# A change to a kernel

A Trainium2 kernel in raw Bass for eight cores. Each change is traced through the code before it is run; then its result is given, and at the end why.

## The inputs

From the reference program:

~~~python
kernel_name = 'mk_seq_preln_d1_jaxref_2048_7141a3'
~~~

The reference program's inputs, by name, type and shape, before any split over the cores:

~~~text
L0_attn_x: float32 [1, 16384, 2048]
L0_attn_W: float32 [2048, 2048]
L0_attn_lam_logit: float32 [4]
L0_attn_eta: float32 [4]
L0_attn_gamma: float32 [2048]
L0_attn_beta: float32 [2048]
L0_ffn_SU_ug: float32 [2048]
L0_ffn_SU_dp: float32 [8192]
L0_ffn_Wscale_ug: float32 [16384]
L0_ffn_Wscale_dp: float32 [2048]
L0_ffn_W_up: float32 [8192, 2048]
L0_ffn_W_gate: float32 [8192, 2048]
L0_ffn_W_down: float32 [2048, 8192]
~~~

## The kernel

This version passes the check below. Parts that the changes do not touch are left out, as marked.

~~~python
import numpy as np
import contextlib
import concourse.bass as bass
import concourse.mybir as mybir
from concourse.bass_utils import run_bass_kernel_spmd
F32 = mybir.dt.float32
BF16 = mybir.dt.bfloat16
AF = mybir.ActivationFunctionType
ALU = mybir.AluOpType
NCORE = 8
T = 2048
D = 2048
J = 8192
TC = T // 128
DC = D // 128
JC = J // 128
PREV = (NCORE - 1) * TC
NX = PREV + TC
NB = D // 64
NS = 4 * JC
EPS = 1e-5
SCALE = 64.0
RING = 11
FAR = 5.0e5
WH0 = 32
def tile_order():
    tiles = []
    for j in range(TC):
        tiles.append(("O", j))
        tiles += [("P", 6 * j + p) for p in range(6)]
    return tiles + [("P", p) for p in range(6 * TC, PREV)]
XTILES = tile_order()
OWN_AT = [n for n, (kind, _) in enumerate(XTILES) if kind == "O"]
PREV_AT = [n for n, (kind, _) in enumerate(XTILES) if kind == "P"]
PERIOD = 7
Z_BY = [0, 0, 10, 20, 30, 40, 50, 58]
def slot_order():
    slots, visit_of = [], []
    visits = []
    def block(jcs, groups):
        first = len(visits)
        visits.extend(jcs)
        for g in groups:
            for i, jc in enumerate(jcs):
                slots.append((jc, g))
                visit_of.append(first + i)
    for jc in range(8):
        block([jc], [0])
    block([8, 9, 10, 11], [0, 1])
    block([12, 13, 14, 15], [0, 1, 2])
    block([0, 1], [1, 2, 3])
    for jc in range(2, 8):
        block([jc], [1, 2, 3])
    for jc in range(8, 12):
        block([jc], [2, 3])
        block([jc + 4], [3])
    for jc in range(16, JC):
        block([jc], [0, 1, 2, 3])
    return slots, visit_of, visits
SLOTS, VISIT_OF, VISITS = slot_order()
LAST_SLOT = [max(n for n, v in enumerate(VISIT_OF) if v == w) for w in range(len(VISITS))]
SLOT_OF = {s: n for n, s in enumerate(SLOTS)}
H_AT = {7: 7, 8: 13, 9: 19, 10: 26, 11: 40, 12: 44, 13: 57, 14: 63, 15: 70}
T_AT = {1: 23, 2: 61, 3: 99}
U_AT = {1: 31, 2: 69, 3: 107}
SQ_AT = {5: 6, 6: 12, 7: 19, 8: 31, 9: 34, 10: 38, 11: 56, 12: 70, 13: 73, 14: 77, 15: 94}
XH_AT = {5: 9, 6: 15, 7: 21, 8: 33, 9: 36, 10: 41, 11: 59, 12: 72, 13: 75, 14: 79, 15: 97}
def build_nc():
    nc = bass.Bass("TRN2", target_bir_lowering=False)
    xfull = nc.dram_tensor("xfull", [PREV * 128, D], F32, kind="ExternalInput")
    xown = nc.dram_tensor("xown", [T, D], F32, kind="ExternalInput")
    wzT = nc.dram_tensor("wzT", [D, D], F32, kind="ExternalInput")
    wug = nc.dram_tensor("wug", [2 * JC, 128, DC * 128], F32, kind="ExternalInput")
    wdn = nc.dram_tensor("wdn", [NB, 128, JC * 64], F32, kind="ExternalInput")
    cpain = nc.dram_tensor("cpain", [128, 10 + PREV], F32, kind="ExternalInput")
    cpbin = nc.dram_tensor("cpbin", [128, 385 + DC + 3 * JC], F32, kind="ExternalInput")
    cpcin = nc.dram_tensor("cpcin", [128, 256], BF16, kind="ExternalInput")
    exin = nc.dram_tensor("exin", [68, T], F32, kind="ExternalInput")
    gammain = nc.dram_tensor("gammain", [1, D], F32, kind="ExternalInput")
    betain = nc.dram_tensor("betain", [1, D], F32, kind="ExternalInput")
    wsdpin = nc.dram_tensor("wsdpin", [1, D], F32, kind="ExternalInput")
    yout = nc.dram_tensor("yout", [T, D], F32, kind="ExternalOutput")
    x2_dram = nc.dram_tensor("x2_dram", [T, D], F32, kind="Internal")
    v_dram = nc.dram_tensor("v_dram", [4, 128, JC, 512], BF16, kind="Internal")
    wdh_dram = nc.dram_tensor("wdh_dram", [NB, 128, JC, 64], BF16, kind="Internal")
    top = contextlib.ExitStack()
    def sem(name):
        return top.enter_context(nc.semaphore(name))
    def sb(name, shape, dt=F32):
        return top.enter_context(nc.sbuf_tensor(name, shape, dt))
    def ps(stack, name, shape, dt=F32):
        return stack.enter_context(nc.psum_tensor(name, shape, dt))
# ... lines 93 to 96 left out
    s_o = [sem("s_o0"), sem("s_o1")]
    s_gb = sem("s_gb")
    s_x = [sem(f"s_x{i}") for i in range(3)]
    s_x2st = [sem(f"s_x2st{i}") for i in range(3)]
    s_wc = [sem(f"s_wc{i}") for i in range(4)]
    s_wdn = sem("s_wdn")
    s_wdh = [sem("s_wdh0"), sem("s_wdh1")]
    s_vst = [sem(f"s_vst{i}") for i in range(4)]
# ... lines 105 to 113 left out
    pe_h = sem("pe_h")
    pe_ut = sem("pe_ut")
    pe_uh = sem("pe_uh")
    pe_gate = sem("pe_gate")
    pe_up = sem("pe_up")
# ... lines 119 to 128 left out
    dv_hbn = sem("dv_hbn")
    dv_hmv = sem("dv_hmv")
    dv_hg = sem("dv_hg")
    dv_x2 = sem("dv_x2")
    dv_ut = sem("dv_ut")
    dv_uh = sem("dv_uh")
    dv_bu = sem("dv_bu")
# ... lines 136 to 147 left out
    ac_h = sem("ac_h")
# ... lines 149 to 158 left out
    gp_xb = sem("gp_xb")
# ... lines 160 to 180 left out
    K = 1024
    arena = nc.sbuf_base + 4096
    def at(name, shape, dt, off):
        return nc.alloc_sbuf_tensor_at(name, shape, dt, offset=arena + off)
# ... lines 185 to 207 left out
    uT_s = at("uT_s", [128, DC * T], BF16, 0)
# ... lines 209 to 213 left out
    gam_b = at("gam_b", [128, D], F32, 112 * K)
    bet_b = at("bet_b", [128, D], F32, 120 * K)
    clm = at("clm", [68, D], BF16, 192 * K)
    ubf3 = at("ubf3", [128, DC * 512], BF16, 176 * K)
    win = at("win", [128, JC * 64], F32, 64 * K)
    wbp = at("wbp", [128, JC * 64], BF16, 80 * K)
    wbq = at("wbq", [128, JC * 64], BF16, 88 * K)
    wbf = [at(f"wbf{i}", [128, JC * 64], BF16, (96 + 8 * i) * K) for i in range(2)]
    who = [at(f"who{i}", [128, JC * 64], BF16, (112 + 8 * i) * K) for i in range(2)]
    wcb = [at(f"wcb{i}", [128, 2 * DC * 128], BF16, (128 + 8 * i) * K) for i in range(4)]
    wcb_3 = at("wcb_3", [128, 2 * DC * 128], BF16, 56 * K)
    vch = [at(f"vch{i}", [128, 512], BF16, (160 + i) * K) for i in range(4)]
    vch_0 = [at(f"vch_0{i}", [128, 512], BF16, (32 + i) * K) for i in range(4)]
    vb = [at(f"vb{i}", [128, JC * 512], BF16, (64 - 64 * i) * K) for i in range(2)]
# ... lines 228 to 241 left out
    pg = [bank[2], bank[4]]
    pu = [bank[3], bank[5]]
# ... lines 244 to 246 left out
    def u_bank(g, i):
        return (0, 1, 6, 7)[i % 4] if g == 0 else i % 2
    def u_of(g, c):
        return uT_s[:, (16 * g + c) * 512:(16 * g + c + 1) * 512]
    def xt(j):
        return xt14 if j == 14 else xt3[j % 3]
    def wcb_of(v):
        return wcb_3 if v == 3 else wcb[v % 4]
    def vch_of(n):
        return vch_0[n] if n < 4 else vch[n % 4]
    def hmv(j):
        return mv[:, 2 * j:2 * j + 2]
    def stat(name, j):
        col = 64 + 16 * ("sum", "ssq", "m2", "sqm", "var", "veps", "hrs", "xrs", "nb").index(name) + j
        return mv[:, col:col + 1]
    def wr_mov(i, k):
        return wr[i][:, :].rearrange("p (b c d) -> p b c d", b=8, c=4)[:, :, k, :]
    def wh_product(n, part):
        b, k = (n - 7 - WH0) // 5, (n - 7 - WH0) % 5
        return 8 * b + 2 * k + part if 0 <= b < NB and k < 4 else None
    def ut_done(g, p):
        return (16 * g + 2 * p - 6, 8) if g else (2 * (p // 2 + 1), 2 * ((p + 1) // 2))
    def uh_done(g, c):
        return (16 * g + c - 7, 8) if g else (c // 2 + 1, (c + 1) // 2)
    def pe_program(pe):
        def prev_sums(n):
            i = XTILES[n][1]
            pe.wait_ge(s_p[i % RING], 16 * (i // RING + 1))
            pe.wait_ge(gp_w4, i + 1)
            for c in range(DC):
                pe.matmul(pp[:, 4 * c:4 * c + 4], ring[i % RING][:, c * 128:(c + 1) * 128],
                          w8b[i % 8][:, 0:4], start=(i == 0 and c == 0), stop=False)
            pe.matmul(pp[:, 64:68], ones[:, :], w8b[i % 8][:, 4:8],
                      start=False, stop=(i == PREV - 1)).then_inc(pe_x, 1)
        def own_transposes(j, half):
            pe.wait_ge(ac_xb, j + 1)
            if 2 * j + half:
                pe.wait_ge(ac_xt, 2 * j + half)
            for c in range(8 * half, 8 * half + 8):
                ins = pe.transpose(pt[:, (c % 8) * 128:(c % 8 + 1) * 128],
                                   xb[:, c * 128:(c + 1) * 128], i128b_s)
            ins.then_inc(pe_xt, 1)
        def own_z(j, first, last):
            for i in range(first, last):
                q, c = i // DC, i % DC
                m = 4 * j + q
                if i == 0:
                    pe.wait_ge(ac_xt, 2 * j + 2)
                    pe.wait_ge(s_w, 16 * DC)
                if c == 0 and m >= 2:
                    pe.wait_ge(ac_z, m - 1)
                ins = pe.matmul(pz[m % 2][:, :], xnT[j % 2][:, c * 128:(c + 1) * 128],
                                wz[:, c * D + q * 512:c * D + (q + 1) * 512],
                                start=(c == 0), stop=(c == DC - 1))
                if c == DC - 1:
                    ins.then_inc(pe_z, 1)
        def own_state(j, s):
            pe.wait_ge(ac_z, 4 * j + s + 1)
            pe.matmul(pcl[s][0:68, :], clpad[:, 64 - 4 * j:132 - 4 * j],
                            z[j][:, s * 512:(s + 1) * 512], start=(j == 0), stop=False)
        pe.wait_ge(dv_step, 1)
        for n in range(NX):
            j, d = n // PERIOD, n % PERIOD
            if j < TC and d == 0:
                if j:
                    own_z(j - 1, Z_BY[6], Z_BY[7])
                continue
            prev_sums(n)
            if j == TC and d == 0:
                own_z(j - 1, Z_BY[6], 64)
            if j < TC and d == 1:
                if j == 0:
                    pe.wait_ge(s_const, 16 * 3)
                own_transposes(j, 0)
                if j:
                    own_z(j - 1, Z_BY[7], 64)
                own_transposes(j, 1)
            if j < TC and d >= 2:
                own_z(j, Z_BY[d - 1], Z_BY[d])
            if d == 2 and 1 <= j <= TC:
                if j == 1:
                    pe.wait_ge(dv_set, 1)
                for s in range(4):
                    own_state(j - 1, s)
        pe.wait_ge(dv_pp, 1)
        for s in range(4):
            for c in range(DC):
                ins = pe.matmul(pcl[s][0:68, :], pppad[:, c * 68:(c + 1) * 68],
# ... lines 335 to 337 left out
        def h_part(j, q):
            m = 4 * j + q
            if j == 0:
                pe.wait_ge(dv_clm, q + 1)
            if m >= 2:
                pe.wait_ge(ac_h, m - 1)
            if j == 5 and q < 2:
                uh_evacuated(uh_done(0, DC - 1))
            e = slice(q * 512, (q + 1) * 512)
            pe.matmul(ph[m % 2][:, :], bmat[:, :], z[j][:, e], start=True, stop=False)
            pe.matmul(ph[m % 2][:, :], amat[:, j * 128:(j + 1) * 128], clm[:, e],
                      start=False, stop=True).then_inc(pe_h, 1)
        def u_evacuated(done):
            for want, sm in zip(done, (ac_ut, dv_ut)):
                if want:
                    pe.wait_ge(sm, want)
        def uh_evacuated(done):
            for want, sm in zip(done, (ac_uh, dv_uh)):
                if want:
                    pe.wait_ge(sm, want)
        def u_transposes(g, p):
            pe.wait_ge(ac_xh, 4 * g + 4)
            if g == 0 and p in (2, 3):
                pe.wait_ge(ac_h, 20)
            if g and p < 2:
                uh_evacuated(uh_done(g - 1, DC - 2 + p))
            back = 2 if g else 4
            if p >= back:
                u_evacuated(ut_done(g, p - back))
            for c in (2 * p, 2 * p + 1):
                for t in range(4):
                    q = (c % 2) * 512 + t * 128
                    ins = pe.transpose(put[u_bank(g, p)][:, q:q + 128],
                                       xh[t][:, c * 128:(c + 1) * 128], i128b_s)
            ins.then_inc(pe_ut, 1)
        def u_hadamard(g, c):
            back = 2 if g else 4
            u_evacuated(ut_done(g, max(c // 2, 8 - back + c if c < back else 0)))
            if c >= back:
                uh_evacuated(uh_done(g, c - back))
            pe.matmul(bank[u_bank(g, c)][:, :], h128_s, u_of(g, c),
                      start=True, stop=True).then_inc(pe_uh, 1)
        for j in range(5):
            for q in range(4):
                h_part(j, q)
        for p in range(8):
            u_transposes(0, p)
        for c in range(DC):
            u_hadamard(0, c)
        for j in (5, 6):
            for q in range(4):
                h_part(j, q)
        def wh_matmul(n, part):
            m = wh_product(n, part)
            if m is None:
                return
            b, i = m // 8, m % 8
            pe.wait_ge(dv_wh, b + 1)
            if m >= 2:
                pe.wait_ge(ac_wh, m - 1)
            pe.matmul(pw[part][:, :], h128_s, wbf[b % 2][:, i * 512:(i + 1) * 512],
                      start=True, stop=True).then_inc(pe_wh, 1)
        def beside(n, quarter):
            k = 4 * n + quarter
            for j, first in H_AT.items():
                if first <= k < first + 4:
                    h_part(j, k - first)
            for g in (1, 2, 3):
                if T_AT[g] <= k < T_AT[g] + 8:
                    u_transposes(g, k - T_AT[g])
                if U_AT[g] <= k < U_AT[g] + 8:
                    u_hadamard(g, 2 * (k - U_AT[g]))
                    u_hadamard(g, 2 * (k - U_AT[g]) + 1)
            if quarter % 2:
                wh_matmul(n, quarter // 2)
        def ug_products(out, w, i, g, n, part, done):
            for c in range(DC):
                ins = pe.matmul(out[:, :], w[:, (16 * i + c) * 128:(16 * i + c + 1) * 128],
                                u_of(g, c), start=(c == 0), stop=(c == DC - 1))
                if c == 7:
                    beside(n, 2 * part)
            ins.then_inc(done, 1)
            beside(n, 2 * part + 1)
        for n, (jc, g) in enumerate(SLOTS):
            v = VISIT_OF[n]
            pe.wait_ge(s_wc[v % 4], 32 * (v // 4 + 1))
            pe.wait_ge(dv_bu, 8 * (g + 1))
            if n >= 2:
                pe.wait_ge(ac_sil, n - 1)
            ug_products(pg[n % 2], wcb_of(v), 1, g, n, 0, pe_gate)
            if n >= 2:
                pe.wait_ge(dv_v, n - 1)
            ug_products(pu[n % 2], wcb_of(v), 0, g, n, 1, pe_up)
        pe.wait_ge(ac_wh, 8 * NB)
        for grp in range(16):
            tb, dq = grp // 4, grp % 4
# ... lines 434 to 449 left out
    def dve_program(dv):
        steps = [0]
        def step(ins):
            steps[0] += 1
            ins.then_inc(dv_step, 1)
        def wait_step():
            dv.wait_ge(dv_step, steps[0])
        def weights_of_earlier():
            for k in range(4):
                dv.wait_ge(ac_ew, k + 1)
                e = ew[:, :].rearrange("p (i k) -> p i k", k=4)[:, :, k]
                dv.scalar_tensor_tensor(e, expo_s, FAR, e,
                                        ALU.is_lt, ALU.mult).then_inc(dv_ew, 1)
# ... lines 463 to 488 left out
        def aggregate(n):
            dv.wait_ge(dv_bn, n + 1)
            dv.bn_aggr(mv[:, 2 * n:2 * n + 2], bst[n % 3][:, :]).then_inc(dv_mv, 1)
# ... lines 492 to 521 left out
            dv.tensor_copy(clm[:, s * 512:(s + 1) * 512], pcl[s][0:68, :]).then_inc(dv_clm, 1)
        def u_butterfly(g, first, last):
            own = uT_s[:, g * 8192:(g + 1) * 8192].rearrange("p (c t) -> p c t", t=512)
            other = uT_s[:, (g + 1) * 8192:(g + 2) * 8192] if g < 3 else ubf3[:, :]
            tmp = other.rearrange("p (c t) -> p c t", t=512)
            for k in range(first, last):
                lvl, sub = k // 2, k % 2
                src, dst = (own, tmp) if lvl % 2 == 0 else (tmp, own)
                d = 1 << lvl
                lo, hi = [src.rearrange("p (a two d) t -> p a two d t", two=2, d=d)[:, :, i, :, :]
                          for i in range(2)]
                out = dst.rearrange("p (a two d) t -> p a two d t", two=2, d=d)[:, :, sub, :, :]
                if k == 0:
                    for want, sm in zip(uh_done(g, DC - 1), (ac_uh, dv_uh)):
                        dv.wait_ge(sm, want)
                    if g == 1:
                        for i in range(4):
                            dv.wait_ge(s_vst[i], 16)
                    if g == 2:
                        dv.wait_ge(s_x2st[2], 16 * 4)
                if sub == 0 and (g or k):
                    dv.wait_ge(dv_bu, 8 * g + k)
                (dv.tensor_sub if sub else dv.tensor_add)(out, lo, hi).then_inc(dv_bu, 1)
        def h_sums(j):
            for q in range(4):
                dv.wait_ge(ac_h, 4 * j + q + 1)
                ins = dv.bn_stats(bst[j % 2][:, 6 * q:6 * q + 6],
                                  hs[j % 2][:, q * 512:(q + 1) * 512])
            ins.then_inc(dv_hbn, 1)
            dv.wait_ge(dv_hbn, j + 1)
            dv.bn_aggr(hmv(j), bst[j % 2][:, :]).then_inc(dv_hmv, 1)
        def x2_of(j):
            if j == 0:
                dv.wait_ge(s_gb, 32)
            dv.wait_ge(dv_hmv, j + 1)
            dv.scalar_tensor_tensor(hs[j % 2][:, :], hs[j % 2][:, :], hmv(j)[:, 0:1],
                                    gam_b[:, :], ALU.subtract, ALU.mult).then_inc(dv_hg, 1)
            dv.wait_ge(gp_hrs, j + 1)
            dv.wait_ge(gp_xb, j + 1)
            dv.wait_ge(dv_hg, j + 1)
            dv.scalar_tensor_tensor(xt(j)[:, :], hs[j % 2][:, :], stat("hrs", j), xt(j)[:, :],
                                    ALU.mult, ALU.add, accum_out=stat("sum", j)).then_inc(dv_x2, 1)
        for j in range(5):
            h_sums(j)
            x2_of(j)
        for p in range(1, 8, 2):
            dv.wait_ge(pe_ut, p + 1)
            for c in (2 * p, 2 * p + 1):
                dv.tensor_scalar(u_of(0, c), put[u_bank(0, p)][:, (c % 2) * 512:(c % 2 + 1) * 512],
                                 suT[:, c:c + 1], None, ALU.mult).then_inc(dv_ut, 1)
        for c in range(1, DC, 2):
            dv.wait_ge(pe_uh, c + 1)
            dv.tensor_copy(u_of(0, c), bank[u_bank(0, c)][:, :]).then_inc(dv_uh, 1)
        u_butterfly(0, 0, 8)
        def halves(buf, dist):
            vv = buf[:, :].rearrange("p (g two q) -> p g two q", two=2, q=dist * 64)
            return vv[:, :, 0, :], vv[:, :, 1, :]
# ... lines 579 to 602 left out
        def v_of(n):
            jc, r = SLOTS[n][0], n % 2
            dv.wait_ge(ac_sil, n + 1)
            dv.wait_ge(pe_up, n + 1)
            if n == 4:
                dv.wait_ge(pe_h, 36)
            if n >= 8:
                dv.wait_ge(s_vst[n % 4], 16 * (n // 4))
            dv.scalar_tensor_tensor(vch_of(n)[:, :], pu[r][:, :], vscT[:, jc:jc + 1],
                                    silb[n % 2][:, :], ALU.mult, ALU.mult).then_inc(dv_v, 1)
        h_sums(5)
        x2_of(5)
        v_of(0)
        h_sums(6)
        x2_of(6)
        v_of(1)
        h_sums(7)
        v_of(2)
        x2_of(7)
        v_of(3)
        h_sums(8)
        v_of(4)
        x2_of(8)
        v_of(5)
        h_sums(9)
        x2_of(9)
        v_of(6)
        h_sums(10)
        v_of(7)
        x2_of(10)
        v_of(8)
        u_butterfly(1, 0, 2)
        v_of(9)
        u_butterfly(1, 2, 5)
        v_of(10)
        u_butterfly(1, 5, 8)
        v_of(11)
        h_sums(11)
        v_of(12)
        x2_of(11)
        v_of(13)
        h_sums(12)
        x2_of(12)
        v_of(14)
        h_sums(13)
        v_of(15)
        x2_of(13)
        v_of(16)
        h_sums(14)
        x2_of(14)
        v_of(17)
        v_of(18)
        u_butterfly(2, 0, 3)
        v_of(19)
        u_butterfly(2, 3, 5)
        v_of(20)
        u_butterfly(2, 5, 8)
        v_of(21)
        h_sums(15)
        x2_of(15)
        for n in range(22, 28):
            v_of(n)
        u_butterfly(3, 0, 3)
        v_of(28)
        u_butterfly(3, 3, 5)
        v_of(29)
        u_butterfly(3, 5, 8)
        for n in range(30, NS):
            v_of(n)
            m = n - WH0
# ... lines 673 to 690 left out
    def act_program(ac):
        ac.dma_start(out=cpa_s[:, :], in_=cpain[:, :]).then_inc(s_lam, 16)
        ac.dma_start(out=cpc_s[:, :], in_=cpcin[:, :]).then_inc(s_const, 16)
        ac.dma_start(out=cpb_s[:, :], in_=cpbin[:, :]).then_inc(s_const, 16)
        ac.dma_start(out=ex_s[:, :], in_=exin[:, :]).then_inc(s_const, 16)
# ... lines 696 to 703 left out
        def matrices():
            ac.wait_ge(s_const, 16 * 3)
            for k in range(4):
                ac.activation(dec[k][:, :], td_s, AF.Exp,
                              scale=lnl[:, k:k + 1]).then_inc(ac_ex, 1)
            ac.wait_ge(dv_step, 7)
            for k in range(4):
                ac.activation(dec[k][:, 0:1], rend_s, AF.Exp,
                              scale=lnl[:, k:k + 1]).then_inc(ac_ex, 1)
            ac.activation(extmp[:, :], ex_s[:, :], AF.Exp, scale=lnl[0:68, 4:5]).then_inc(ac_ex, 1)
        def own_centred(j):
            n = OWN_AT[j]
            ac.wait_ge(dv_mv, n + 1)
            if j:
                ac.wait_ge(pe_xt, 2 * j)
            ac.activation(xb[:, :], xo[j % 2][:, :], AF.Identity,
                          bias=mv[:, 2 * n:2 * n + 1], scale=-1.0).then_inc(ac_xb, 1)
        def own_turned(j, half):
            ac.wait_ge(pe_xt, 2 * j + half + 1)
            if half == 0 and j >= 2:
                ac.wait_ge(pe_z, 4 * (j - 1))
            ac.copy(xnT[j % 2][:, half * 1024:(half + 1) * 1024], pt[:, :]).then_inc(ac_xt, 1)
        def own_z(j, q):
            m = 4 * j + q
            if m == 0:
                ac.wait_ge(dv_set, 1)
            ac.wait_ge(pe_z, m + 1)
            ac.wait_ge(gp_rs, j + 1)
            ac.activation(z[j][:, q * 512:(q + 1) * 512], pz[m % 2][:, :], AF.Identity,
                          scale=rso[:, j:j + 1]).then_inc(ac_z, 1)
# ... lines 734 to 744 left out
        def h_out(j, q):
            ac.wait_ge(pe_h, 4 * j + q + 1)
            if j >= 2:
                ac.wait_ge(dv_x2, j - 1)
            ac.copy(hs[j % 2][:, q * 512:(q + 1) * 512],
                    ph[(4 * j + q) % 2][:, :]).then_inc(ac_h, 1)
        def u_turned(g, p):
            ac.wait_ge(pe_ut, 8 * g + p + 1)
            if g:
                ac.wait_ge(dv_bu, 8 * g)
            for c in (2 * p, 2 * p + 1):
                ac.activation(u_of(g, c), put[u_bank(g, p)][:, (c % 2) * 512:(c % 2 + 1) * 512],
                              AF.Identity, scale=suT[:, c:c + 1]).then_inc(ac_ut, 1)
        def u_out(g, c):
            ac.wait_ge(pe_uh, 16 * g + c + 1)
            ac.copy(u_of(g, c), bank[u_bank(g, c)][:, :]).then_inc(ac_uh, 1)
        def square(j):
            ac.wait_ge(dv_x2, j + 1)
            if j >= 4:
                ac.wait_ge(pe_ut, 8 * (j // 4))
            ac.activation(xh[j % 4][:, :], xt(j)[:, :], AF.Square,
                          accum_out=stat("ssq", j)).then_inc(ac_sq, 1)
        def normalize(j):
            ac.wait_ge(gp_nb, j + 1)
            ac.activation(xh[j % 4][:, :], xt(j)[:, :], AF.Identity, bias=stat("nb", j),
                          scale=stat("xrs", j)).then_inc(ac_xh, 1)
        def silu(n):
            ac.wait_ge(pe_gate, n + 1)
            if n >= 2:
                ac.wait_ge(dv_v, n - 1)
            jc = SLOTS[n][0]
            ac.activation(silb[n % 2][:, :], pg[n % 2][:, :], AF.Silu,
                          scale=wsgT[:, jc:jc + 1]).then_inc(ac_sil, 1)
# ... lines 778 to 787 left out
        def h_chunk(j):
            for q in range(4):
                h_out(j, q)
# ... lines 791 to 799 left out
        h_chunk(4)
        normalize(2)
        square(3)
        normalize(3)
        for p in range(0, 8, 2):
            u_turned(0, p)
        for c in range(0, DC, 2):
            u_out(0, c)
        square(4)
        h_chunk(5)
        normalize(4)
        h_chunk(6)
        def beside(n, quarter):
            k = 4 * n + quarter
            for j, first in H_AT.items():
                if first <= k < first + 4:
                    h_out(j, k - first)
            for g in (1, 2, 3):
                if T_AT[g] <= k < T_AT[g] + 8:
                    u_turned(g, k - T_AT[g])
                if U_AT[g] <= k < U_AT[g] + 8:
                    u_out(g, 2 * (k - U_AT[g]))
                    u_out(g, 2 * (k - U_AT[g]) + 1)
            if quarter % 2:
                wh_out(n, quarter // 2)
            for j, at_k in SQ_AT.items():
                if at_k == k:
                    square(j)
            for j, at_k in XH_AT.items():
                if at_k == k:
                    normalize(j)
# ... lines 831 to 835 left out
        def load_x2(n):
            tb, dq, t = n // 16, n // 4 % 4, n % 4
            r = (tb * 4 + t) * 128
            if n >= 8:
                ac.wait_ge(s_y[n % 8], 16 * (n // 8))
            ac.dma_start(out=xe[n % 8][:, :],
                         in_=x2_dram[r:r + 128, dq * 512:(dq + 1) * 512]).then_inc(s_x2[n % 8], 16)
# ... lines 843 to 857 left out
    def sp_program(sy):
        for j in range(TC):
            if j >= 2:
                sy.wait_ge(ac_xb, j - 1)
            sy.dma_start(out=xo[j % 2][:, :],
                         in_=xown[j * 128:(j + 1) * 128, :]).then_inc(s_o[j % 2], 16)
        def load_x(j):
            sy.dma_start(out=xt(j)[:, :],
                         in_=xown[j * 128:(j + 1) * 128, :]).then_inc(s_x[j % 3], 16)
        def store_x2(j):
            sy.wait_ge(dv_x2, j + 1)
            sy.dma_start(out=x2_dram[j * 128:(j + 1) * 128, :],
                         in_=xt(j)[:, :]).then_inc(s_x2st[j % 3], 16)
        def reload_x(j):
            sy.wait_ge(s_x2st[j % 3], 16 * (j // 3))
            sy.wait_ge(ac_xh, j - 2)
            load_x(j)
        def store_v(n):
            jc, g = SLOTS[n]
            sy.wait_ge(dv_v, n + 1)
            sy.dma_start(out=v_dram[g, :, jc, :], in_=vch_of(n)[:, :]).then_inc(s_vst[n % 4], 16)
        def stored_v(n):
            for i in range(4):
                sy.wait_ge(s_vst[i], 16 * ((n - i) // 4 + 1))
        def load_v(tb, p):
            sy.dma_start(out=vb[tb % 2][:, p * 4096:(p + 1) * 4096],
                         in_=v_dram[tb, :, p * 8:(p + 1) * 8, :].rearrange("q c t -> q (c t)")
                         ).then_inc(s_vp[p], 16)
        def load_wr(n):
            dq, quad = n // 16 % 4, n % 16
            sy.dma_start(out=wr[n % 8][:, :].rearrange("q (b k) -> q b k", b=8),
                         in_=wdh_dram[dq * 8:(dq + 1) * 8, :, quad * 4:(quad + 1) * 4, :]
                         .rearrange("b q c d -> q b (c d)")).then_inc(s_wr[n % 8], 16)
# ... lines 891 to 895 left out
        sy.dma_start(out=gam_b[:, :], in_=gammain[0:1, :].broadcast_to([128, D])).then_inc(s_gb, 16)
        sy.dma_start(out=bet_b[:, :], in_=betain[0:1, :].broadcast_to([128, D])).then_inc(s_gb, 16)
        sy.wait_ge(pe_x, PREV)
        load_x(1)
        sy.wait_ge(pe_cl, 4)
        load_x(2)
        for j in range(6):
            store_x2(j)
            reload_x(j + 3)
        store_v(0)
        store_x2(6)
        store_v(1)
        reload_x(9)
        store_v(2)
        store_x2(7)
        store_v(3)
        reload_x(10)
        store_v(4)
        store_x2(8)
        store_v(5)
        reload_x(11)
        store_x2(9)
        store_v(6)
        reload_x(12)
        store_v(7)
        store_x2(10)
        store_v(8)
        reload_x(13)
        sy.wait_ge(pe_h, 48)
        load_x(14)
        for n in range(9, 14):
            store_v(n)
        store_x2(11)
        store_v(14)
        store_x2(12)
        store_v(15)
        store_x2(13)
        store_v(16)
        reload_x(15)
        store_x2(14)
        for n in range(17, 22):
            store_v(n)
        store_x2(15)
        for n in range(22, NS):
            store_v(n)
            if n == 27:
                sy.wait_ge(s_x2st[0], 16 * 6)
                sy.wait_ge(s_x2st[1], 16 * 5)
                sy.wait_ge(ac_xh, TC)
                sy.dma_start(out=win[:, :], in_=wdn[0, :, :]).then_inc(s_wdn, 16)
            m = n - WH0
# ... lines 947 to 961 left out
        sy.dma_start(out=wsd_b[:, :], in_=wsdpin[0:1, :].broadcast_to([128, D])).then_inc(s_wsd, 16)
# ... lines 963 to 970 left out
    def pool_program(gp):
        steps = [0]
        def step(ins):
            steps[0] += 1
            ins.then_inc(gp_step, 1)
        def wait_step():
            gp.wait_ge(gp_step, steps[0])
        def load_prev(i):
            if i >= RING:
                gp.wait_ge(pe_x, i - RING + 1)
            gp.dma_start(out=ring[i % RING][:, :],
                         in_=xfull[i * 128:(i + 1) * 128, :]).then_inc(s_p[i % RING], 16)
# ... lines 983 to 1022 left out
        def add_beta(j):
            gp.wait_ge(s_x[j % 3], 16 * (j // 3 + 1))
            gp.tensor_tensor(xt(j)[:, :], xt(j)[:, :], bet_b[:, :], ALU.add).then_inc(gp_xb, 1)
        def h_deviation(j):
            gp.wait_ge(dv_hmv, j + 1)
            step(gp.tensor_scalar(stat("veps", j), hmv(j)[:, 1:2], EPS, 1.0, ALU.add, ALU.mult))
            wait_step()
            gp.tensor_tensor(stat("hrs", j), stat("veps", j), nhalf[:, 0:1],
                             ALU.pow).then_inc(gp_hrs, 1)
        def x2_deviation(j):
            gp.wait_ge(ac_sq, j + 1)
            step(gp.tensor_scalar(stat("m2", j), stat("sum", j), 1.0 / D, 1.0, ALU.mult, ALU.mult))
            step(gp.tensor_scalar(stat("var", j), stat("ssq", j), 1.0 / D, EPS, ALU.mult, ALU.add))
            wait_step()
            step(gp.tensor_tensor(stat("sqm", j), stat("m2", j), stat("m2", j), ALU.mult))
            wait_step()
            step(gp.tensor_tensor(stat("var", j), stat("var", j), stat("sqm", j), ALU.subtract))
            wait_step()
            step(gp.tensor_tensor(stat("xrs", j), stat("var", j), nhalf[:, 0:1], ALU.pow))
            wait_step()
            gp.tensor_scalar(stat("nb", j), stat("m2", j), stat("xrs", j), -1.0, ALU.mult,
                             ALU.mult).then_inc(gp_nb, 1)
        def load_w(v):
            if v == 0 or v == 1:
                gp.wait_ge(pe_h, 8 * v + 8)
            elif v == 2:
                gp.wait_ge(pe_h, 24)
            elif v == 3:
                gp.wait_ge(pe_cl, 4)
            else:
                gp.wait_ge(pe_up, LAST_SLOT[v - 4] + 1)
            if v == 7:
                gp.wait_ge(pe_h, 32)
            for i in range(2):
                gp.dma_start(out=wcb_of(v)[:, i * 2048:(i + 1) * 2048],
                             in_=wug[2 * VISITS[v] + i, :, :]).then_inc(s_wc[v % 4], 16)
        gp.wait_ge(s_gb, 32)
        add_beta(0)
        for j in range(4):
            h_deviation(j)
            add_beta(j + 1)
            x2_deviation(j)
        load_w(0)
        load_w(1)
        load_w(3)
        h_deviation(4)
        add_beta(5)
        x2_deviation(4)
        load_w(2)
        h_deviation(5)
        add_beta(6)
        load_w(4)
        x2_deviation(5)
        h_deviation(6)
        add_beta(7)
        load_w(5)
        x2_deviation(6)
        h_deviation(7)
        add_beta(8)
        load_w(6)
        x2_deviation(7)
        h_deviation(8)
        add_beta(9)
        load_w(7)
        load_w(8)
        h_deviation(9)
        load_w(9)
        add_beta(10)
        h_deviation(10)
        load_w(10)
        x2_deviation(8)
        load_w(11)
        x2_deviation(9)
        x2_deviation(10)
        add_beta(11)
        h_deviation(11)
        load_w(12)
        add_beta(12)
        load_w(13)
        x2_deviation(11)
        h_deviation(12)
        add_beta(13)
        load_w(14)
        h_deviation(13)
        add_beta(14)
        load_w(15)
        h_deviation(14)
        x2_deviation(12)
        x2_deviation(13)
        x2_deviation(14)
        add_beta(15)
        h_deviation(15)
        x2_deviation(15)
        for n in range(NS):
            v = VISIT_OF[n] + 4
            if n == LAST_SLOT[VISIT_OF[n]] and 16 <= v < len(VISITS):
                load_w(v)
            m = n - 11 - WH0
            if m >= 0 and m % 5 == 0 and m // 5 < NB:
# ... lines 1122 to 1137 left out
def _hadamard(n):
    h = np.array([[1.0]], dtype=np.float64)
    while h.shape[0] < n:
        h = np.block([[h, h], [h, -h]])
    return h
_NC_CACHE = [None]
def kernel(**inputs):
    import ml_dtypes
    x = np.asarray(inputs["L0_attn_x"])
    W = np.asarray(inputs["L0_attn_W"])
# ... lines 1148 to 1161 left out
    def by_j(w):
        return w.reshape(JC, 128, DC, 128).transpose(0, 3, 2, 1).reshape(JC, 128, DC * 128)
    def columns(v):
        return np.ascontiguousarray(v.reshape(-1, 128).T).astype(np.float32)
    wug = np.ascontiguousarray(np.stack([by_j(W_up), by_j(W_gate)], axis=1)
                               ).reshape(2 * JC, 128, DC * 128)
# ... lines 1168 to 1210 left out
~~~

## The check

Each version is built for the chip and then run in the instruction-level simulator with its race detector on. The run must end, and the outputs must be finite and agree with the reference within bounds. A version can fail by a data race, a semaphore race, a deadlock, NaN or inf, wrong values, a read of memory that it has not written, or a refusal by the build. The simulator fills memory that was never written with NaN and refuses most reads of bytes that still belong to an earlier tile.

## Change 1, to the kernel above

~~~diff
--- before.py
+++ after.py
@@ -24,16 +24,18 @@
 FAR = 5.0e5
 WH0 = 32
 def tile_order():
-    tiles = []
+    tiles, p = [], 0
     for j in range(TC):
         tiles.append(("O", j))
-        tiles += [("P", 6 * j + p) for p in range(6)]
-    return tiles + [("P", p) for p in range(6 * TC, PREV)]
+        for _ in range(6 if j < 4 else 7):
+            tiles.append(("P", p))
+            p += 1
+    return tiles + [("P", i) for i in range(p, PREV)]
 XTILES = tile_order()
 OWN_AT = [n for n, (kind, _) in enumerate(XTILES) if kind == "O"]
 PREV_AT = [n for n, (kind, _) in enumerate(XTILES) if kind == "P"]
-PERIOD = 7
-Z_BY = [0, 0, 10, 20, 30, 40, 50, 58]
+def z_by(j):
+    return [0, 0, 10, 20, 30, 40, 50, 58] if j < 4 else [0, 0, 9, 18, 27, 36, 45, 52, 58]
 def slot_order():
     slots, visit_of = [], []
     visits = []
@@ -46,25 +48,30 @@
                 visit_of.append(first + i)
     for jc in range(8):
         block([jc], [0])
-    block([8, 9, 10, 11], [0, 1])
-    block([12, 13, 14, 15], [0, 1, 2])
+    block([8, 9, 10, 11, 12], [0, 1])
+    block([13, 14, 15, 16], [0, 1, 2])
     block([0, 1], [1, 2, 3])
     for jc in range(2, 8):
         block([jc], [1, 2, 3])
-    for jc in range(8, 12):
+    for jc in range(8, 13):
         block([jc], [2, 3])
-        block([jc + 4], [3])
-    for jc in range(16, JC):
+        if jc < 12:
+            block([jc + 5], [3])
+    for jc in range(17, JC):
         block([jc], [0, 1, 2, 3])
     return slots, visit_of, visits
 SLOTS, VISIT_OF, VISITS = slot_order()
 LAST_SLOT = [max(n for n, v in enumerate(VISIT_OF) if v == w) for w in range(len(VISITS))]
+W_BUF = [(0, 1, 2, 4, 0, 1, 2, 3, 0, 1, 2, 3, 4)[v] if v < 13 else (v - 13) % 4
+         for v in range(len(VISITS))]
+W_USE = [W_BUF[:v].count(b) + 1 for v, b in enumerate(W_BUF)]
+W_LAST = [max([u for u in range(v) if W_BUF[u] == b], default=None) for v, b in enumerate(W_BUF)]
 SLOT_OF = {s: n for n, s in enumerate(SLOTS)}
-H_AT = {7: 7, 8: 13, 9: 19, 10: 26, 11: 40, 12: 44, 13: 57, 14: 63, 15: 70}
-T_AT = {1: 23, 2: 61, 3: 99}
-U_AT = {1: 31, 2: 69, 3: 107}
-SQ_AT = {5: 6, 6: 12, 7: 19, 8: 31, 9: 34, 10: 38, 11: 56, 12: 70, 13: 73, 14: 77, 15: 94}
-XH_AT = {5: 9, 6: 15, 7: 21, 8: 33, 9: 36, 10: 41, 11: 59, 12: 72, 13: 75, 14: 79, 15: 97}
+H_AT = {6: 3, 7: 10, 8: 16, 9: 22, 10: 29, 11: 36, 12: 42, 13: 59, 14: 65, 15: 73}
+T_AT = {1: 26, 2: 63, 3: 92}
+U_AT = {1: 34, 2: 71, 3: 100}
+SQ_AT = {4: 3, 5: 10, 6: 16, 7: 22, 8: 42, 9: 44, 10: 47, 11: 59, 12: 72, 13: 75, 14: 79, 15: 88}
+XH_AT = {4: 5, 5: 12, 6: 18, 7: 25, 8: 43, 9: 46, 10: 49, 11: 62, 12: 74, 13: 77, 14: 81, 15: 90}
 def build_nc():
     nc = bass.Bass("TRN2", target_bir_lowering=False)
     xfull = nc.dram_tensor("xfull", [PREV * 128, D], F32, kind="ExternalInput")
@@ -97,8 +104,9 @@
     s_o = [sem("s_o0"), sem("s_o1")]
     s_gb = sem("s_gb")
     s_x = [sem(f"s_x{i}") for i in range(3)]
+    s_xl = sem("s_xl")
     s_x2st = [sem(f"s_x2st{i}") for i in range(3)]
-    s_wc = [sem(f"s_wc{i}") for i in range(4)]
+    s_wc = [sem(f"s_wc{i}") for i in range(5)]
     s_wdn = sem("s_wdn")
     s_wdh = [sem("s_wdh0"), sem("s_wdh1")]
     s_vst = [sem(f"s_vst{i}") for i in range(4)]
@@ -129,6 +137,7 @@
     dv_hbn = sem("dv_hbn")
     dv_hmv = sem("dv_hmv")
     dv_hg = sem("dv_hg")
+    dv_xb = sem("dv_xb")
     dv_x2 = sem("dv_x2")
     dv_ut = sem("dv_ut")
     dv_uh = sem("dv_uh")
@@ -221,7 +230,7 @@
     wbf = [at(f"wbf{i}", [128, JC * 64], BF16, (96 + 8 * i) * K) for i in range(2)]
     who = [at(f"who{i}", [128, JC * 64], BF16, (112 + 8 * i) * K) for i in range(2)]
     wcb = [at(f"wcb{i}", [128, 2 * DC * 128], BF16, (128 + 8 * i) * K) for i in range(4)]
-    wcb_3 = at("wcb_3", [128, 2 * DC * 128], BF16, 56 * K)
+    wcb.append(at("wcb4", [128, 2 * DC * 128], BF16, 56 * K))
     vch = [at(f"vch{i}", [128, 512], BF16, (160 + i) * K) for i in range(4)]
     vch_0 = [at(f"vch_0{i}", [128, 512], BF16, (32 + i) * K) for i in range(4)]
     vb = [at(f"vb{i}", [128, JC * 512], BF16, (64 - 64 * i) * K) for i in range(2)]
@@ -250,8 +259,6 @@
         return uT_s[:, (16 * g + c) * 512:(16 * g + c + 1) * 512]
     def xt(j):
         return xt14 if j == 14 else xt3[j % 3]
-    def wcb_of(v):
-        return wcb_3 if v == 3 else wcb[v % 4]
     def vch_of(n):
         return vch_0[n] if n < 4 else vch[n % 4]
     def hmv(j):
@@ -305,29 +312,34 @@
             pe.matmul(pcl[s][0:68, :], clpad[:, 64 - 4 * j:132 - 4 * j],
                             z[j][:, s * 512:(s + 1) * 512], start=(j == 0), stop=False)
         pe.wait_ge(dv_step, 1)
+        j = 0
         for n in range(NX):
-            j, d = n // PERIOD, n % PERIOD
-            if j < TC and d == 0:
+            if n in OWN_AT:
+                j = OWN_AT.index(n)
                 if j:
-                    own_z(j - 1, Z_BY[6], Z_BY[7])
+                    own_z(j - 1, z_by(j - 1)[-2], z_by(j - 1)[-1])
                 continue
+            d = n - OWN_AT[j]
             prev_sums(n)
-            if j == TC and d == 0:
-                own_z(j - 1, Z_BY[6], 64)
-            if j < TC and d == 1:
+            if d == 1:
                 if j == 0:
                     pe.wait_ge(s_const, 16 * 3)
                 own_transposes(j, 0)
                 if j:
-                    own_z(j - 1, Z_BY[7], 64)
+                    own_z(j - 1, z_by(j - 1)[-1], 64)
                 own_transposes(j, 1)
-            if j < TC and d >= 2:
-                own_z(j, Z_BY[d - 1], Z_BY[d])
-            if d == 2 and 1 <= j <= TC:
+            elif d < len(z_by(j)) - 1:
+                own_z(j, z_by(j)[d - 1], z_by(j)[d])
+            elif d == len(z_by(j)) - 1:
+                own_z(j, z_by(j)[d - 1], 64)
+            if d == 2 and j:
                 if j == 1:
                     pe.wait_ge(dv_set, 1)
                 for s in range(4):
                     own_state(j - 1, s)
+            if d == len(z_by(j)):
+                for s in range(4):
+                    own_state(j, s)
         pe.wait_ge(dv_pp, 1)
         for s in range(4):
             for c in range(DC):
@@ -341,7 +353,7 @@
                 pe.wait_ge(dv_clm, q + 1)
             if m >= 2:
                 pe.wait_ge(ac_h, m - 1)
-            if j == 5 and q < 2:
+            if j == 6 and q < 2:
                 uh_evacuated(uh_done(0, DC - 1))
             e = slice(q * 512, (q + 1) * 512)
             pe.matmul(ph[m % 2][:, :], bmat[:, :], z[j][:, e], start=True, stop=False)
@@ -358,7 +370,7 @@
         def u_transposes(g, p):
             pe.wait_ge(ac_xh, 4 * g + 4)
             if g == 0 and p in (2, 3):
-                pe.wait_ge(ac_h, 20)
+                pe.wait_ge(ac_h, 24)
             if g and p < 2:
                 uh_evacuated(uh_done(g - 1, DC - 2 + p))
             back = 2 if g else 4
@@ -377,16 +389,13 @@
                 uh_evacuated(uh_done(g, c - back))
             pe.matmul(bank[u_bank(g, c)][:, :], h128_s, u_of(g, c),
                       start=True, stop=True).then_inc(pe_uh, 1)
-        for j in range(5):
+        for j in range(6):
             for q in range(4):
                 h_part(j, q)
         for p in range(8):
             u_transposes(0, p)
         for c in range(DC):
             u_hadamard(0, c)
-        for j in (5, 6):
-            for q in range(4):
-                h_part(j, q)
         def wh_matmul(n, part):
             m = wh_product(n, part)
             if m is None:
@@ -420,14 +429,14 @@
             beside(n, 2 * part + 1)
         for n, (jc, g) in enumerate(SLOTS):
             v = VISIT_OF[n]
-            pe.wait_ge(s_wc[v % 4], 32 * (v // 4 + 1))
+            pe.wait_ge(s_wc[W_BUF[v]], 32 * W_USE[v])
             pe.wait_ge(dv_bu, 8 * (g + 1))
             if n >= 2:
                 pe.wait_ge(ac_sil, n - 1)
-            ug_products(pg[n % 2], wcb_of(v), 1, g, n, 0, pe_gate)
+            ug_products(pg[n % 2], wcb[W_BUF[v]], 1, g, n, 0, pe_gate)
             if n >= 2:
                 pe.wait_ge(dv_v, n - 1)
-            ug_products(pu[n % 2], wcb_of(v), 0, g, n, 1, pe_up)
+            ug_products(pu[n % 2], wcb[W_BUF[v]], 0, g, n, 1, pe_up)
         pe.wait_ge(ac_wh, 8 * NB)
         for grp in range(16):
             tb, dq = grp // 4, grp % 4
@@ -550,20 +559,34 @@
             ins.then_inc(dv_hbn, 1)
             dv.wait_ge(dv_hbn, j + 1)
             dv.bn_aggr(hmv(j), bst[j % 2][:, :]).then_inc(dv_hmv, 1)
-        def x2_of(j):
+        def h_scaled(j):
             if j == 0:
                 dv.wait_ge(s_gb, 32)
             dv.wait_ge(dv_hmv, j + 1)
             dv.scalar_tensor_tensor(hs[j % 2][:, :], hs[j % 2][:, :], hmv(j)[:, 0:1],
                                     gam_b[:, :], ALU.subtract, ALU.mult).then_inc(dv_hg, 1)
+        def x2_of(j):
+            if j < 2:
+                dv.wait_ge(gp_xb, j + 1)
+            else:
+                if j == 14:
+                    dv.wait_ge(s_xl, 16)
+                else:
+                    dv.wait_ge(s_x[j % 3], 16 * (j // 3 + 1))
+                dv.tensor_add(xt(j)[:, :], xt(j)[:, :], bet_b[:, :]).then_inc(dv_xb, 1)
+                dv.wait_ge(dv_xb, j - 1)
             dv.wait_ge(gp_hrs, j + 1)
-            dv.wait_ge(gp_xb, j + 1)
             dv.wait_ge(dv_hg, j + 1)
             dv.scalar_tensor_tensor(xt(j)[:, :], hs[j % 2][:, :], stat("hrs", j), xt(j)[:, :],
                                     ALU.mult, ALU.add, accum_out=stat("sum", j)).then_inc(dv_x2, 1)
-        for j in range(5):
+        def finish(j):
+            h_scaled(j)
+            x2_of(j)
+        for j in range(4):
             h_sums(j)
-            x2_of(j)
+            finish(j)
+        h_sums(4)
+        h_scaled(4)
         for p in range(1, 8, 2):
             dv.wait_ge(pe_ut, p + 1)
             for c in (2 * p, 2 * p + 1):
@@ -610,63 +633,68 @@
                 dv.wait_ge(s_vst[n % 4], 16 * (n // 4))
             dv.scalar_tensor_tensor(vch_of(n)[:, :], pu[r][:, :], vscT[:, jc:jc + 1],
                                     silb[n % 2][:, :], ALU.mult, ALU.mult).then_inc(dv_v, 1)
+        x2_of(4)
         h_sums(5)
-        x2_of(5)
         v_of(0)
+        finish(5)
+        v_of(1)
         h_sums(6)
-        x2_of(6)
-        v_of(1)
+        finish(6)
+        v_of(2)
         h_sums(7)
-        v_of(2)
-        x2_of(7)
         v_of(3)
+        finish(7)
+        v_of(4)
         h_sums(8)
-        v_of(4)
-        x2_of(8)
+        finish(8)
         v_of(5)
         h_sums(9)
-        x2_of(9)
         v_of(6)
+        finish(9)
+        v_of(7)
         h_sums(10)
-        v_of(7)
-        x2_of(10)
         v_of(8)
+        finish(10)
+        v_of(9)
         u_butterfly(1, 0, 2)
-        v_of(9)
+        v_of(10)
         u_butterfly(1, 2, 5)
-        v_of(10)
+        v_of(11)
         u_butterfly(1, 5, 8)
-        v_of(11)
+        v_of(12)
         h_sums(11)
-        v_of(12)
-        x2_of(11)
         v_of(13)
+        finish(11)
+        v_of(14)
         h_sums(12)
-        x2_of(12)
-        v_of(14)
+        finish(12)
+        v_of(15)
         h_sums(13)
-        v_of(15)
-        x2_of(13)
         v_of(16)
+        finish(13)
+        v_of(17)
         h_sums(14)
-        x2_of(14)
-        v_of(17)
         v_of(18)
-        u_butterfly(2, 0, 3)
+        finish(14)
         v_of(19)
-        u_butterfly(2, 3, 5)
+        h_sums(15)
         v_of(20)
+        finish(15)
+        v_of(21)
+        u_butterfly(2, 0, 2)
+        v_of(22)
+        u_butterfly(2, 2, 5)
+        v_of(23)
         u_butterfly(2, 5, 8)
-        v_of(21)
-        h_sums(15)
-        x2_of(15)
-        for n in range(22, 28):
-            v_of(n)
-        u_butterfly(3, 0, 3)
+        v_of(24)
+        v_of(25)
+        v_of(26)
+        u_butterfly(3, 0, 2)
+        v_of(27)
+        u_butterfly(3, 2, 5)
         v_of(28)
-        u_butterfly(3, 3, 5)
+        u_butterfly(3, 5, 8)
         v_of(29)
-        u_butterfly(3, 5, 8)
         for n in range(30, NS):
             v_of(n)
             m = n - WH0
@@ -800,15 +828,12 @@
         h_chunk(4)
         normalize(2)
         square(3)
+        h_chunk(5)
         normalize(3)
         for p in range(0, 8, 2):
             u_turned(0, p)
         for c in range(0, DC, 2):
             u_out(0, c)
-        square(4)
-        h_chunk(5)
-        normalize(4)
-        h_chunk(6)
         def beside(n, quarter):
             k = 4 * n + quarter
             for j, first in H_AT.items():
@@ -862,8 +887,8 @@
             sy.dma_start(out=xo[j % 2][:, :],
                          in_=xown[j * 128:(j + 1) * 128, :]).then_inc(s_o[j % 2], 16)
         def load_x(j):
-            sy.dma_start(out=xt(j)[:, :],
-                         in_=xown[j * 128:(j + 1) * 128, :]).then_inc(s_x[j % 3], 16)
+            sy.dma_start(out=xt(j)[:, :], in_=xown[j * 128:(j + 1) * 128, :]
+                         ).then_inc(s_xl if j == 14 else s_x[j % 3], 16)
         def store_x2(j):
             sy.wait_ge(dv_x2, j + 1)
             sy.dma_start(out=x2_dram[j * 128:(j + 1) * 128, :],
@@ -899,43 +924,53 @@
         load_x(1)
         sy.wait_ge(pe_cl, 4)
         load_x(2)
-        for j in range(6):
+        for j in range(4):
             store_x2(j)
             reload_x(j + 3)
+        store_x2(4)
         store_v(0)
+        reload_x(7)
+        store_x2(5)
+        store_v(1)
+        reload_x(8)
         store_x2(6)
-        store_v(1)
+        store_v(2)
+        store_v(3)
         reload_x(9)
-        store_v(2)
         store_x2(7)
-        store_v(3)
+        store_v(4)
         reload_x(10)
-        store_v(4)
         store_x2(8)
         store_v(5)
-        reload_x(11)
+        store_v(6)
         store_x2(9)
-        store_v(6)
-        reload_x(12)
         store_v(7)
+        store_v(8)
         store_x2(10)
-        store_v(8)
-        reload_x(13)
+        store_v(9)
         sy.wait_ge(pe_h, 48)
         load_x(14)
-        for n in range(9, 14):
-            store_v(n)
+        store_v(10)
+        reload_x(11)
+        reload_x(12)
+        store_v(11)
+        reload_x(13)
+        store_v(12)
+        store_v(13)
         store_x2(11)
         store_v(14)
         store_x2(12)
         store_v(15)
+        store_v(16)
         store_x2(13)
-        store_v(16)
+        store_v(17)
         reload_x(15)
+        store_v(18)
         store_x2(14)
-        for n in range(17, 22):
-            store_v(n)
+        store_v(19)
+        store_v(20)
         store_x2(15)
+        store_v(21)
         for n in range(22, NS):
             store_v(n)
             if n == 27:
@@ -1050,72 +1085,68 @@
             elif v == 3:
                 gp.wait_ge(pe_cl, 4)
             else:
-                gp.wait_ge(pe_up, LAST_SLOT[v - 4] + 1)
-            if v == 7:
-                gp.wait_ge(pe_h, 32)
+                if v == 7:
+                    gp.wait_ge(pe_h, 32)
+                else:
+                    gp.wait_ge(pe_up, LAST_SLOT[W_LAST[v]] + 1)
             for i in range(2):
-                gp.dma_start(out=wcb_of(v)[:, i * 2048:(i + 1) * 2048],
-                             in_=wug[2 * VISITS[v] + i, :, :]).then_inc(s_wc[v % 4], 16)
+                gp.dma_start(out=wcb[W_BUF[v]][:, i * 2048:(i + 1) * 2048],
+                             in_=wug[2 * VISITS[v] + i, :, :]).then_inc(s_wc[W_BUF[v]], 16)
         gp.wait_ge(s_gb, 32)
         add_beta(0)
-        for j in range(4):
-            h_deviation(j)
-            add_beta(j + 1)
-            x2_deviation(j)
+        add_beta(1)
+        load_w(3)
+        h_deviation(0)
+        x2_deviation(0)
+        h_deviation(1)
         load_w(0)
+        x2_deviation(1)
+        h_deviation(2)
+        x2_deviation(2)
         load_w(1)
-        load_w(3)
+        h_deviation(3)
+        x2_deviation(3)
         h_deviation(4)
-        add_beta(5)
+        load_w(2)
         x2_deviation(4)
-        load_w(2)
         h_deviation(5)
-        add_beta(6)
         load_w(4)
+        load_w(5)
         x2_deviation(5)
         h_deviation(6)
-        add_beta(7)
-        load_w(5)
+        load_w(6)
         x2_deviation(6)
         h_deviation(7)
-        add_beta(8)
-        load_w(6)
+        load_w(7)
+        load_w(12)
+        load_w(8)
         x2_deviation(7)
         h_deviation(8)
-        add_beta(9)
-        load_w(7)
-        load_w(8)
+        load_w(9)
+        load_w(10)
         h_deviation(9)
-        load_w(9)
-        add_beta(10)
+        load_w(11)
         h_deviation(10)
-        load_w(10)
         x2_deviation(8)
-        load_w(11)
         x2_deviation(9)
         x2_deviation(10)
-        add_beta(11)
         h_deviation(11)
-        load_w(12)
-        add_beta(12)
         load_w(13)
+        load_w(14)
         x2_deviation(11)
         h_deviation(12)
-        add_beta(13)
-        load_w(14)
+        load_w(15)
         h_deviation(13)
-        add_beta(14)
-        load_w(15)
+        load_w(16)
+        x2_deviation(12)
         h_deviation(14)
-        x2_deviation(12)
         x2_deviation(13)
         x2_deviation(14)
-        add_beta(15)
         h_deviation(15)
         x2_deviation(15)
         for n in range(NS):
             v = VISIT_OF[n] + 4
-            if n == LAST_SLOT[VISIT_OF[n]] and 16 <= v < len(VISITS):
+            if n == LAST_SLOT[VISIT_OF[n]] and 17 <= v < len(VISITS):
                 load_w(v)
             m = n - 11 - WH0
             if m >= 0 and m % 5 == 0 and m // 5 < NB:
~~~

### Trace

1. The diff, in order.
   - `tile_order`, `z_by`: six P tiles per O tile for j<4, then seven. `PERIOD` and `Z_BY` go.
   - `slot_order`: blocks become 8–12 on groups 0,1 and 13–16 on groups 0,1,2.
   - `W_BUF`, `W_USE`, `W_LAST`: five weight buffers. `wcb4` at 56K replaces `wcb_3`, and `s_wc` has five entries.
   - `H_AT`, `T_AT`, `U_AT`, `SQ_AT`, `XH_AT`: new quarter numbers.
   - `s_xl`, `dv_xb`: new semaphores. Beta is added on DVE from j=2.
   - PE: own-tile loop by `OWN_AT`; six h rows before the u transposes.
   - DVE: `h_scaled`, `x2_of`, `finish`, and a new order of `v_of` and `u_butterfly`.
   - ACT: `h_chunk(5)` moves up; 4 and 6 move into `beside`.
   - SP: new order of stores and reloads.
   - Pool: new order of `load_w`, fewer `add_beta`.

2. Own-tile loop. O tiles sit at 0,7,14,21,28,36,…,116, and P tiles used inside number 24+84=108, leaving 4, so n ends at 127. For j=0, d=2..6 gives products 0–50; the next O tile gives 50–58; d=1 gives 58–64. For j=4, d=2..7 gives 0–52, then 52–58 at the O tile and 58–64 at d=1. For j=15, d=8 gives `own_z(j, 52, 64)` and d=9 runs `own_state(15, s)`; d reaches 11. Every product is issued once. Closed.

3. Slots by hand. 0–7 are (jc,0). Slots 8–12 are jc 8–12 on g=0 and 13–17 the same on g=1. Slots 18–21, 22–25 and 26–29 are jc 13–16 on g=0,1,2. Visit 12 is last used at slot 17, visit 3 at slot 3.

4. Weight buffers. Buffer 4 holds visit 3, then visit 12. `load_w(12)` waits `pe_up >= LAST_SLOT[3]+1 = 4`; PE waits `s_wc[4] >= 64` before slot 12. Visit 13 takes buffer 0 after visit 8 (last slot 13), waiting `pe_up >= 14`. Visit 7 is the first user of buffer 3 and waits `pe_h >= 32`. Does `wcb4` (56K–64K) clash with u group 3 (48K–64K), the scratch of `u_butterfly(2, ...)`? That butterfly starts after `v_of(21)`, which waited `pe_up >= 22`, past slot 17. Closed.

5. Beta on DVE. For j=2..13 and 15 the wait is `s_x[j % 3] >= 16*(j//3+1)`; j=11 wants 64 on `s_x[2]`, and its loads are 2,5,8,11. Tile 14 has `s_xl`. The read-after-write is covered by `dv.wait_ge(dv_xb, j - 1)`: j=2 wants 1, the first increment. The VectorE page of the Trainium skill says a same-engine read after write needs such a wait. Closed.

6. h rows against DVE order. `h_out(6)` at k=3 waits `dv_x2 >= 5`; `x2_of(4)` precedes `v_of(0)`. `h_out(7)` at k=10 (slot 2) waits 6, and `finish(5)` follows `v_of(0)`. `h_out(9)` at k=22 (slot 5) waits 8, and `finish(7)` follows `v_of(3)`. `h_sums(9)` needs k=22..25, that is, through slot 6 quarter 1, and precedes only `v_of(6)`. `h_out(11)` at k=36 waits 10, and `finish(9)` follows `v_of(6)`. `h_out(13)` at k=59 (slot 14) waits 12, and `finish(11)` follows `v_of(13)`. `h_out(15)` at k=73 (slot 18) waits 14, and `finish(13)` follows `v_of(16)`. No cycle here.

7. SP reloads. `reload_x(7)` waits `ac_xh >= 5`, met by `normalize(4)` at k=5; it is used in `finish(7)` after `v_of(3)`. `reload_x(11)` waits 9, met by `normalize(8)` at k=43 (slot 10), and `finish(11)` comes after `v_of(13)`. `load_x(14)` waits `pe_h >= 48`, met at k=39. No block.

8. Groups 1 and 2 of u. T_AT[1]=26: `ac_xh >= 8` comes from k=25, and `dv_bu >= 8` is done before slot 0. T_AT[2]=63 is slot 15 quarter 3; `u_turned(2, 0)` waits `dv_bu >= 16`, whose last increment follows `v_of(11)`, that is, `pe_up >= 12`. PE has passed that, so it runs.

9. Group 3. T_AT[3]=92 is slot 23 quarter 0, so p=0,1,2,3 fall at k=92..95, all in slot 23. `u_turned(3, 0)` on ACT runs `ac.wait_ge(dv_bu, 8 * g)`, which is `dv_bu >= 24`. Only `u_butterfly` increments `dv_bu`: 8 for group 0, 16 after group 1, and group 2 reaches 24 at its step k=7. That step is in `u_butterfly(2, 5, 8)`, which DVE now issues after `v_of(23)`. `v_of(23)` runs `dv.wait_ge(pe_up, n + 1)`, which is `pe_up >= 24`. Can PE reach that 24th increment first?

10. PE in slot 23. `ug_products` for the up half has part=1. At c == 7 it calls `beside(n, 2 * part)`, quarter 2, k=94, before the loop ends and before `ins.then_inc(done, 1)`. At k=94 it runs `u_transposes(3, 2)`. With g=3, `back` is 2 and p=2, so `u_evacuated(ut_done(3, 0))` waits `ac_ut >= 16*3+0-6 = 42` and `dv_ut >= 8`.

11. Is 42 reachable without `u_turned(3, 0)`? ACT counts 8 in group 0 (p=0,2,4,6, two each), 24 after group 1, 40 after group 2. Counts 41 and 42 are exactly the two activations of `u_turned(3, 0)`. They sit behind `dv_bu >= 24`. No other instruction increments `ac_ut` in the printed lines.

12. The ring: PE holds at k=94 for `ac_ut >= 42`; ACT holds in `u_turned(3, 0)` for `dv_bu >= 24`; DVE holds in `v_of(23)` for `pe_up >= 24`; PE would give that only after the transposes at k=94. ACT's placement of `silu(23)` is left out, but it does not matter: even if it comes first, `v_of(23)` still needs `pe_up`. `dv_bu` stands at 8+8+5=21. The former kernel had T_AT[3]=99 (slot 24 quarter 3) and finished butterfly 2 after `v_of(20)`, so it had no such ring.

13. Remaining places. Pool: `x2_deviation(4)` waits `square(4)` at k=3 of slot 0, after `load_w(0)`, `load_w(1)`, `load_w(2)` and `load_w(3)`; no ring. Butterfly 3 after `v_of(26)` lies past the halt. `matrices`, `wh_op`, `wh_out` and parts of `kernel` and `sp_program` are left out and not guessed at; the ring uses only printed lines.

14. Weighing. No unordered access was found before slot 23, and buffer 4 closes by `pe_up`. The ring of step 12 does not depend on timing: every schedule that reaches slot 23 stops there. The forecast is a deadlock among PE, ACT and DVE.

Verdict before the run: it deadlocks (chance of passing: 3 in 100).

### Result

The version deadlocked.

~~~text
DeadlockException: Deadlock detected!
simulate(): machine quiescent with 5 timeline(s) still parked — deadlock:
  Core 0: ACT waits for DVE, DVE waits for ACT.
  Core 0: ACT is stuck at I-23521 (EventSemaphore, just before kernel.py:784): dv_bu (Sem195) is 21 and must be >= 24. DVE I-20649 (TensorTensor, kernel.py:553) would add 1, but comes 4 instructions after I-20645, where DVE is stuck; 10 more instructions would add to it.
  Core 0: DVE is stuck at I-20645 (EventSemaphore, just before kernel.py:634): ac_sil (Sem213) is 23 and must be >= 24. ACT I-23526 (Activation, kernel.py:804) would add 1, but comes 5 instructions after I-23521, where ACT is stuck; 232 more instructions would add to it.
  Core 0: PE is stuck at I-5464 (EventSemaphore, just before kernel.py:382): ac_ut (Sem211) is 40 and must be >= 42. ACT I-23522 (Activation, kernel.py:784) would add 1, but comes 1 instruction after I-23521, where ACT is stuck; 15 more instructions would add to it.
  Core 0: PL is stuck at I-27658 (EventSemaphore, just before kernel.py:1093): pe_up (Sem177) is 23 and must be >= 27. PE I-5481 (Matmult, kernel.py:424) would add 1, but comes 17 instructions after I-5464, where PE is stuck; 232 more instructions would add to it.
  Core 0: SP is stuck at I-25240 (EventSemaphore, just before kernel.py:903): dv_v (Sem196) is 23 and must be >= 24. DVE I-20648 (TensorScalarPtr, kernel.py:634) would add 1, but comes 3 instructions after I-20645, where DVE is stuck; 232 more instructions would add to it.
~~~

## Trying a fix

Step 12 found this ring. The message shows ACT's `dv_bu` at 21 of 24 and PE's `ac_ut` at 40 of 42. DVE, though, stops in `v_of(23)` on `ac_sil`, 23 of 24, because `silu(23)` follows `u_turned(3, 0)`. Group 3 must start after slot 23's work.

~~~diff
--- before.py
+++ after.py
@@ -69,6 +69,6 @@
 SLOT_OF = {s: n for n, s in enumerate(SLOTS)}
 H_AT = {6: 3, 7: 10, 8: 16, 9: 22, 10: 29, 11: 36, 12: 42, 13: 59, 14: 65, 15: 73}
-T_AT = {1: 26, 2: 63, 3: 92}
-U_AT = {1: 34, 2: 71, 3: 100}
+T_AT = {1: 26, 2: 63, 3: 96}
+U_AT = {1: 34, 2: 71, 3: 104}
 SQ_AT = {4: 3, 5: 10, 6: 16, 7: 22, 8: 42, 9: 44, 10: 47, 11: 59, 12: 72, 13: 75, 14: 79, 15: 88}
 XH_AT = {4: 5, 5: 12, 6: 18, 7: 25, 8: 43, 9: 46, 10: 49, 11: 62, 12: 74, 13: 77, 14: 81, 15: 90}
~~~

At k=96, PE has given `pe_up` 24 and ACT has passed `silu(23)`, so `v_of(23)` and butterfly 2 can finish. The Hadamards now end at k=111, in slot 27. Butterfly 3 waits for them after `v_of(26)`; slot 27 needs only `dv_v` 26, so no new ring forms. The DVE order and the memory layout stay. The remaining risk is a fault beyond slot 23 or in left-out lines, which the halt hid. Chance of passing: 88 in 100.

The patched version passed the check.

The pass confirms that starting group 3 at k=96 cures the ring; the patched version was not run on a chip. "Group 3 must start after slot 23's work" is too strong: finishing butterfly 2 before `v_of(23)` also breaks the ring, since its last Hadamard is at k=78; that variant was not run. The loop in which ACT calls `silu(n)` is left out, so that ACT passes `silu(23)` before k=96 is read from the message, which puts it five instructions after the `dv_bu` wait of `u_turned(3, 0)`. The patch gives up four quarters of the group 3 advance, but 96 is still before the former 99.

## Why change 1 failed

A wait whose remaining increments all lie behind it in a cycle never ends. The rule comes from the code; the Trainium skill's page on hangs names unsatisfiable semaphore waits as a cause, so a chip would hang too (not run). Before the change, butterfly 2 needed nothing from slot 23. The `dv_bu` wait itself guards real bytes: butterfly 2 uses group 3 of `uT_s` as scratch.

The trace in hindsight. Steps 9 to 11 hold and decide the case. Step 12 is false in "DVE holds in `v_of(23)` for `pe_up >= 24`": DVE parks one wait earlier, on `ac_sil`, so ACT and DVE already close a cycle without PE. The ring through PE is real as well: had `silu(23)` come first, the wait on `pe_up` would still be out of reach behind `u_transposes(3, 2)`. The step said openly that the place of `silu(23)` is left out; the message settles it. Step 13 is loose in listing `matrices` among the parts left out: the `def matrices()` in `act_program` is printed, and only the one in `dve_program` is left out; the forecast does not rest on it. Step 1's "4 and 6 move into `beside`" is loose: `h_chunk(4)` stays where it was, and what moves is `square(4)`, `normalize(4)` and the row of `h_chunk(6)`.

To carry over. When a schedule table moves a stage earlier and another engine's list moves the producer of its wait later, find the slot and quarter of the first wait. Check that no increment it needs lies behind a wait of the other engine that can be met only by something after the first wait. A wait on the same slot is harmless if its own increments come earlier in that slot and do not lie behind such a wait themselves. Check also whether the wait guards only shared scratch.
